# Later slots for the head-output transpose and the output projection in the head-attention schedule

A Trainium2 kernel in raw Bass, reviewed for correctness before it was run.

## The reference

~~~python
import numpy as np
import jax
import jax.numpy as jnp
def _softmax(x, axis=-1):
    return jax.nn.softmax(x, axis=axis)
def _gelu(x):
    return jax.nn.gelu(x, approximate=True)
def _silu(x):
    return jax.nn.silu(x)
def _sigmoid(x):
    return jax.nn.sigmoid(x)
def _layernorm(x, axis=-1, eps=1e-05):
    m = jnp.mean(x, axis=axis, keepdims=True)
    v = jnp.var(x, axis=axis, keepdims=True)
    return (x - m) / jnp.sqrt(v + eps)
def _scatter_add(tgt, idx, src, axis=0):
    return tgt.at[idx].add(src)
def _segment_sum(src, seg, n):
    return jax.ops.segment_sum(src, seg, n)
kernel_name = 'mk_macaron_d1_jaxref_r8_df00b2'
def setup_inputs(seed: int=0):
    np.random.seed(seed)
    _w = jnp.asarray
    def _L0_attn_setup():
        import jax, jax.numpy as jnp
        import numpy as np
        D_MODEL = 128
        key = jax.random.key(seed)
        k1, k2, k3, k4 = jax.random.split(key, 4)
        B, T, D, E = (8, 256, 128, 128)
        x = jax.random.normal(k1, (B, T, D), dtype=jnp.float32)
        Wq = jax.random.normal(k2, (D, E), dtype=jnp.float32) * (1.0 / np.sqrt(D))
        Wk = jax.random.normal(k3, (D, E), dtype=jnp.float32) * (1.0 / np.sqrt(D))
        Wv = jax.random.normal(k4, (D, E), dtype=jnp.float32) * (1.0 / np.sqrt(D))
        return {'x': x, 'Wq': Wq, 'Wk': Wk, 'Wv': Wv}
    _L0_attn_in = _L0_attn_setup()
    def _L0_ffn_setup():
        import jax, jax.numpy as jnp
        import numpy as np
        B, S, H, NH, E, F = (4, 128, 128, 16, 8, 512)
        D = H // NH
        EPS = 1e-05
        def _layernorm(x, g, b):
            mu = jnp.mean(x, axis=-1, keepdims=True)
            var = jnp.var(x, axis=-1, keepdims=True)
            return (x - mu) * jax.lax.rsqrt(var + EPS) * g + b
        key = jax.random.key(seed)
        ks = jax.random.split(key, 16)
        s = 0.02
        return {'x': jax.random.normal(ks[0], (B, S, H), jnp.float32), 'ln1_g': jnp.ones((H,), jnp.float32), 'ln1_b': jnp.zeros((H,), jnp.float32), 'ln2_g': jnp.ones((H,), jnp.float32), 'ln2_b': jnp.zeros((H,), jnp.float32), 'wq': jax.random.normal(ks[1], (H, H), jnp.float32) * s, 'bq': jnp.zeros((H,), jnp.float32), 'wk': jax.random.normal(ks[2], (H, H), jnp.float32) * s, 'bk': jnp.zeros((H,), jnp.float32), 'wv': jax.random.normal(ks[3], (H, H), jnp.float32) * s, 'bv': jnp.zeros((H,), jnp.float32), 'wo': jax.random.normal(ks[4], (H, H), jnp.float32) * s, 'bo': jnp.zeros((H,), jnp.float32), 'gate_w': jax.random.normal(ks[5], (H, E), jnp.float32) * s, 'gate_b': jnp.zeros((E,), jnp.float32), 'w1': jax.random.normal(ks[6], (E, H, F), jnp.float32) * s, 'b1': jnp.zeros((E, F), jnp.float32), 'w2': jax.random.normal(ks[7], (E, F, H), jnp.float32) * s, 'b2': jnp.zeros((E, H), jnp.float32)}
    _L0_ffn_in = _L0_ffn_setup()
    _d = {'L0_attn_x': _L0_attn_in['x'], 'L0_attn_Wq': _L0_attn_in['Wq'], 'L0_attn_Wk': _L0_attn_in['Wk'], 'L0_attn_Wv': _L0_attn_in['Wv'], 'L0_ffn_ln1_g': _L0_ffn_in['ln1_g'], 'L0_ffn_ln1_b': _L0_ffn_in['ln1_b'], 'L0_ffn_ln2_g': _L0_ffn_in['ln2_g'], 'L0_ffn_ln2_b': _L0_ffn_in['ln2_b'], 'L0_ffn_wq': _L0_ffn_in['wq'], 'L0_ffn_bq': _L0_ffn_in['bq'], 'L0_ffn_wk': _L0_ffn_in['wk'], 'L0_ffn_bk': _L0_ffn_in['bk'], 'L0_ffn_wv': _L0_ffn_in['wv'], 'L0_ffn_bv': _L0_ffn_in['bv'], 'L0_ffn_wo': _L0_ffn_in['wo'], 'L0_ffn_bo': _L0_ffn_in['bo'], 'L0_ffn_gate_w': _L0_ffn_in['gate_w'], 'L0_ffn_gate_b': _L0_ffn_in['gate_b'], 'L0_ffn_w1': _L0_ffn_in['w1'], 'L0_ffn_b1': _L0_ffn_in['b1'], 'L0_ffn_w2': _L0_ffn_in['w2'], 'L0_ffn_b2': _L0_ffn_in['b2']}
    _x0 = _d['L0_attn_x']
    _d['L0_attn_x'] = jax.random.normal(jax.random.fold_in(jax.random.key(seed), 1), (4, 512, 128), dtype=_x0.dtype)
    del _x0
    return _d
def reference(L0_attn_x, L0_attn_Wq, L0_attn_Wk, L0_attn_Wv, L0_ffn_ln1_g, L0_ffn_ln1_b, L0_ffn_ln2_g, L0_ffn_ln2_b, L0_ffn_wq, L0_ffn_bq, L0_ffn_wk, L0_ffn_bk, L0_ffn_wv, L0_ffn_bv, L0_ffn_wo, L0_ffn_bo, L0_ffn_gate_w, L0_ffn_gate_b, L0_ffn_w1, L0_ffn_b1, L0_ffn_w2, L0_ffn_b2):
    def _L0_attn_ref(x, Wq, Wk, Wv):
        import jax, jax.numpy as jnp
        import numpy as np
        D_MODEL = 128
        T = x.shape[1]
        Q = x @ Wq
        K = x @ Wk
        V = x @ Wv
        scale = 1.0 / jnp.sqrt(jnp.asarray(D_MODEL, dtype=x.dtype))
        w = jnp.einsum('bte,bse->bts', Q, K) * scale
        causal = jnp.tril(jnp.ones((T, T), dtype=bool))
        w = jnp.where(causal, w, -jnp.inf)
        w = jax.nn.softmax(w, axis=-1)
        return w @ V
    def _L0_ffn_ref(x, ln1_g, ln1_b, ln2_g, ln2_b, wq, bq, wk, bk, wv, bv, wo, bo, gate_w, gate_b, w1, b1, w2, b2):
        import jax, jax.numpy as jnp
        import numpy as np
        B, S, H, NH, E, F = (4, 128, 128, 16, 8, 512)
        D = H // NH
        EPS = 1e-05
        def _layernorm(x, g, b):
            mu = jnp.mean(x, axis=-1, keepdims=True)
            var = jnp.var(x, axis=-1, keepdims=True)
            return (x - mu) * jax.lax.rsqrt(var + EPS) * g + b
        b, s, h = x.shape
        hn = _layernorm(x, ln1_g, ln1_b)
        q = (hn @ wq + bq).reshape(b, s, NH, D).transpose(0, 2, 1, 3)
        k = (hn @ wk + bk).reshape(b, s, NH, D).transpose(0, 2, 1, 3)
        v = (hn @ wv + bv).reshape(b, s, NH, D).transpose(0, 2, 1, 3)
        scores = jnp.einsum('bhqd,bhkd->bhqk', q, k) / jnp.sqrt(jnp.float32(D))
        attn = jax.nn.softmax(scores, axis=-1)
        o = jnp.einsum('bhqk,bhkd->bhqd', attn, v)
        o = o.transpose(0, 2, 1, 3).reshape(b, s, h)
        x = x + (o @ wo + bo)
        hn2 = _layernorm(x, ln2_g, ln2_b).reshape(-1, h)
        logits = hn2 @ gate_w + gate_b
        idx = jnp.argmax(logits, axis=-1)
        mid = jax.nn.relu(jnp.einsum('th,ehf->etf', hn2, w1) + b1[:, None, :])
        y = jnp.einsum('etf,efh->eth', mid, w2) + b2[:, None, :]
        moe = y[idx, jnp.arange(hn2.shape[0])]
        return x + moe.reshape(b, s, h)
    x = L0_attn_x
    x = x + 0.5 * _L0_ffn_ref(_layernorm(x, axis=-1), L0_ffn_ln1_g, L0_ffn_ln1_b, L0_ffn_ln2_g, L0_ffn_ln2_b, L0_ffn_wq, L0_ffn_bq, L0_ffn_wk, L0_ffn_bk, L0_ffn_wv, L0_ffn_bv, L0_ffn_wo, L0_ffn_bo, L0_ffn_gate_w, L0_ffn_gate_b, L0_ffn_w1, L0_ffn_b1, L0_ffn_w2, L0_ffn_b2)
    x = x + _L0_attn_ref(_layernorm(x, axis=-1), L0_attn_Wq, L0_attn_Wk, L0_attn_Wv)
    x = x + 0.5 * _L0_ffn_ref(_layernorm(x, axis=-1), L0_ffn_ln1_g, L0_ffn_ln1_b, L0_ffn_ln2_g, L0_ffn_ln2_b, L0_ffn_wq, L0_ffn_bq, L0_ffn_wk, L0_ffn_bk, L0_ffn_wv, L0_ffn_bv, L0_ffn_wo, L0_ffn_bo, L0_ffn_gate_w, L0_ffn_gate_b, L0_ffn_w1, L0_ffn_b1, L0_ffn_w2, L0_ffn_b2)
    return x
_drawn_inputs = setup_inputs
def setup_inputs(seed=0):
    import zlib
    import numpy as np
    out = dict(_drawn_inputs(seed))
    spreads = {'L0_ffn_ln1_g': (1.0, 0.6),
     'L0_ffn_ln1_b': (0.0, 0.8),
     'L0_ffn_ln2_g': (1.0, 0.2),
     'L0_ffn_ln2_b': (0.0, 0.403),
     'L0_ffn_bq': (0.0, 0.8),
     'L0_ffn_bk': (0.0, 0.8),
     'L0_ffn_bv': (0.0, 0.442),
     'L0_ffn_bo': (0.0, 0.1),
     'L0_ffn_gate_b': (0.0, 0.1),
     'L0_ffn_b1': (0.0, 0.45),
     'L0_ffn_b2': (0.0, 0.1)}
    factors = {'L0_ffn_wq': 8.0, 'L0_ffn_wk': 8.0, 'L0_ffn_wv': 7.476, 'L0_ffn_wo': 3.194}
    for name, (base, spread) in spreads.items():
        noise = np.random.default_rng([zlib.crc32(name.encode()), seed]).standard_normal(out[name].shape)
        drawn = base * np.exp(spread * noise) if base else spread * noise
        out[name] = jnp.asarray(drawn.astype(out[name].dtype))
    for name, factor in factors.items():
        out[name] = (out[name] * factor).astype(out[name].dtype)
    return out
~~~

## The kernel before

This version passed the check below.

Parts that the change does not touch are left out, as marked.

~~~python
from contextlib import ExitStack
import numpy as np
import concourse.bass as bass
from concourse import mybir
F32 = mybir.dt.float32
BF16 = mybir.dt.bfloat16
I32 = mybir.dt.int32
U32 = mybir.dt.uint32
ALU = mybir.AluOpType
ACT = mybir.ActivationFunctionType
AX = mybir.AxisListType
P = 128
B, T = 4, 512
TT = T // P
NT = B * TT
NH, HD = 16, 8
E, F = 8, 512
FC = F // P
EPS = 1e-5
GROUP = 4
GROUPS = NH // GROUP
PARTS = 3
Q_PART = (0, 0, 0, 1, 1, 2)
K_PART = (0, 1, 2, 0, 1, 0)
RUNS = ((0, 3), (3, 2), (5, 1))
STACK = len(Q_PART) * HD
HALF = P // 2
PAIRS = GROUP // 2
UNITS = TT * PAIRS
LAYER_GROUPS = B * GROUPS
LAYER_UNITS = LAYER_GROUPS * UNITS
LEAD = 14
SLOTS = 2 * GROUPS
VW = HD + 1
TILES = NT + E - 1
COLS = TILES + TILES % 2
LDQK = 4
STORED = 2 * len(RUNS) * 16
_AT, _W = {}, 0
for _name, _n in (("ident", P), ("wq", P), ("wk", P), ("wv", P), ("wo", P), ("aq", P), ("ak", P), ("av", P),
                  ("bv", P), ("bo", P), ("causal", P), ("before", P), ("ones", P), ("gate_w", E), ("gate_b", E),
                  ("g1", 1), ("b1", 1), ("g2", 1), ("b2", 1), ("bq", 1), ("bk", 1), ("iota", E),
                  ("row", 1), ("dump", COLS), ("base", E),
                  ("upto", E * E), ("tops", E), ("tile", COLS), ("starts", COLS * E)):
    _AT[_name] = (_W, _W + _n)
    _W += _n
PARAMS = _W
DEEP = 6
SUMS = (2, 7, 2, 2)
THROUGH = 2
APART, ALONE = (6, 3, 4, 5), (7, 7, 7, 7)
ROW = P + 4
REGION = 16
BLOCKS = E * REGION + E - 1
CLEAR = BLOCKS * ROW // 12
ROUTED = ((0, 12), (12, NT))
EW = F + FC * P + FC + P
NEXT = {(2, 2): 0, (3, 2): 1, (4, 2): 2}
PREPARED = len(NEXT)
def stat_number(layer, rows, b):
    return (layer * 3 + ("x", "ffn", "attn").index(rows)) * B + b + 1
def prep_banks(layer, b):
    if layer == 0:
        return 2, 3, 4, 5
    return ALONE if b < THROUGH else APART
def uses(i):
    return len(range(i % DEEP, TILES, DEEP))
def filled_by(layer, j):
    return 16 * (layer * uses(j % DEEP) + j // DEEP + 1)
class Tally:
    def __init__(self, sem):
        self.sem, self.n = sem, 0
    def add(self, ins, by=1):
        ins.then_inc(self.sem, by)
        self.n += by
        return ins
    def now(self):
        return self.n
def ring_entries():
    order = {}
    def put(*key):
        order[key] = len(order)
    def maxima(e):
        for r in range(2):
            put("max", e, r)
    for e in range(LEAD):
        maxima(e)
        if e == UNITS + 2:
            put("mT", 0)
    for e in range(LAYER_UNITS):
        g, u = divmod(e, UNITS)
        if e + LEAD < LAYER_UNITS:
            maxima(e + LEAD)
        if u == MT_AT and g + 1 < LAYER_GROUPS:
            put("mT", g + 1)
        if u == HEADS_AT and g:
            put("oT", g - 1)
        if u == OUT_AT and g and g % GROUPS == 0:
            put("OT", g // GROUPS - 1)
        if u == WO_AT and g > 1 and g % GROUPS == 1:
            put("wo", g // GROUPS - 1)
        if e in ROWS_AT:
            put("uT", ROWS_AT.index(e))
        if e == LOGITS_AT:
            put("lg", 0)
        if e == RANKS_AT:
            put("rk", 0)
    put("oT", LAYER_GROUPS - 1)
    put("OT", B - 1)
    put("wo", B - 1)
    put("uT", B - 1)
    put("lg", 1)
    put("rk", 1)
    return order
FREE_AT = LAYER_UNITS - LEAD
ROWS_AT, LOGITS_AT, RANKS_AT = (FREE_AT + 2, FREE_AT + 3, FREE_AT + 4), FREE_AT + 7, FREE_AT + 11
MT_AT, HEADS_AT, OUT_AT, WO_AT = 4, 5, 7, 1
RING = ring_entries()
PER = len(RING)
RING_BANKS = (0, 1, 7)
ORDER = list(RING)
BY_ACT = {("OT", b) for b in range(B)} | {("mT", g) for g in range(LAYER_GROUPS)} | {("uT", B - 1)}
DVE_READ = {key: sum(o not in BY_ACT for o in ORDER[:r + 1]) for key, r in RING.items()}
DPER = PER - len(BY_ACT)
def program(nc, x, params, experts, out):
    with ExitStack() as ctx:
        def sb(name, shape, dt=F32):
            return ctx.enter_context(nc.sbuf_tensor(name, shape, dt))
        def sem(name):
            return ctx.enter_context(nc.semaphore(name))
        q_dram = nc.dram_tensor("q_stacks", (B, NH, STACK, T), BF16).ap()
        k_dram = nc.dram_tensor("k_stacks", (B, NH, STACK, T), BF16).ap()
        x_dram = nc.dram_tensor("expert_in", (BLOCKS * P, ROW), F32).ap()
        y_dram = nc.dram_tensor("expert_out", ((NT + COLS) * P, P), F32).ap()
        par = sb("par", [P, PARAMS])
        X = sb("X", [P, NT, P])
        U = sb("U", [P, NT, P])
        N = sb("N", [P, NT, ROW])
        Nb = sb("Nb", [P, 2, TT, P])
        Y = sb("Y", [P, NT, P])
        stats = sb("stats", [P, NT, 6])
        mv = sb("mv", [P, NT, 2])
        rstd = sb("rstd", [P, NT, 1])
        nhalf = sb("nhalf", [P, NT])
        shift = sb("shift", [P, NT])
        twice = sb("twice", [P, NT, 1])
        hT = sb("hT", [P, 2, T])
        rest = sb("rest", [P, 2, 2, T])
        parts = sb("parts", [P, 2, 2, PARTS, T], BF16)
        Vall = sb("Vall", [P, B, TT * NH * VW])
        Qs = [sb(f"Qs{i}", [P, NH // 2, T], BF16) for i in range(2)]
        Ks = [sb(f"Ks{i}", [P, NH // 2, T], BF16) for i in range(2)]
        M = sb("M", [P, 2, TT, GROUP])
        Mr = sb("Mr", [P, TT, GROUP])
        zero = sb("zero", [P, TT, GROUP])
        Mp = sb("Mp", [P, 2, TT, 2, PARTS, PAIRS], BF16)
        MT = sb("MT", [PARTS * GROUP, 2, T], BF16)
        Pb = sb("Pb", [P, 8, 2, T])
        oS = sb("oS", [P, 2, T])
        rden = sb("rden", [P, TT, GROUP, 1])
        O = sb("O", [P, TT, P])
        OT = sb("OT", [P, T])
        tmp = sb("tmp", [P, TT, P])
        yt = sb("yt", [P, DEEP, P])
        xt = sb("xt", [P, DEEP, ROW])
        xT = [sb(f"xT{i}", [P, P]) for i in range(2)]
        mid = [sb(f"mid{i}", [P, FC, P]) for i in range(2)]
        identb = sb("identb", [P, P], BF16)
        causalb = sb("causalb", [P, P], BF16)
        onesb = sb("onesb", [PARTS, T], BF16)
        beforeb = sb("beforeb", [P, P], BF16)
        allb = sb("allb", [P, P], BF16)
        gateW = sb("gateW", [P, E])
        gateC = sb("gateC", [P, 1, E])
        gateB = sb("gateB", [P, 1, E])
        L = sb("L", [P, NT, E])
# ... lines 177 to 197 left out
        W = [flat[:, i * EW:(i + 1) * EW] for i in range(DEEP)]
# ... lines 199 to 205 left out
        PS = ctx.enter_context(nc.psum_tensor("PS", [P, 8, T], F32))
# ... lines 207 to 209 left out
        S = {n: sem(n) for n in (
# ... lines 211 to 234 left out
        def _(sp):
# ... lines 236 to 247 left out
            def load_stacks(layer, g):
                b, m0 = g // GROUPS, g % GROUPS * PAIRS
                for r in range(2):
                    for src, to in ((q_dram, Qs[b % 2]), (k_dram, Ks[b % 2])):
                        v = src[b, :, :, :].rearrange("(m r) s t -> r s m t", r=2)[r, :, m0:m0 + PAIRS, :]
                        sp.dma_start(to[r * HALF:r * HALF + STACK, m0:m0 + PAIRS, :], v).then_inc(S[f"qk_loaded{g % SLOTS}"], 16)
            def load_max(layer, g):
                b, m0 = g // GROUPS, g % GROUPS * PAIRS
                sp.wait_ge(S["maxT_ready"], layer * LAYER_GROUPS + g + 1)
                for r in range(2):
# ... lines 258 to 268 left out
            for layer in range(2):
# ... lines 270 to 285 left out
                for i in range(2):
                    sp.wait_ge(S[f"parts_stored{i}"], STORED * 2 * (layer + 1))
                load_stacks(layer, GROUPS)
                for g in range(LAYER_GROUPS):
                    load_max(layer, g)
                    ahead = g + GROUPS + 1
                    if ahead < LAYER_GROUPS:
                        if ahead >= SLOTS:
# ... lines 294 to 323 left out
        def _(pool):
# ... lines 325 to 383 left out
            for layer in range(2):
# ... lines 385 to 388 left out
                for g in range(LAYER_GROUPS):
                    split_max(layer, g)
                    if g % GROUPS == 1:
                        residual_rows(layer, g // GROUPS)
                for b in range(B - 1):
                    inverse_deviations(layer, "ffn", b)
# ... lines 395 to 408 left out
        def _(pe):
# ... lines 410 to 456 left out
            def stage_heads(layer):
# ... lines 458 to 473 left out
                def maxima(e):
                    g, u = divmod(e, UNITS)
                    p, c = divmod(u, TT)
                    b, m = g // GROUPS, g % GROUPS * PAIRS + p
                    if u == 0:
                        pe.wait_ge(S[f"qk_loaded{g % SLOTS}"], 16 * LDQK * (layer * 2 + g // SLOTS + 1))
# ... lines 480 to 492 left out
                def scores(e):
                    g, u = divmod(e, UNITS)
                    kc, p = divmod(u, PAIRS)
                    b, m = g // GROUPS, g % GROUPS * PAIRS + p
                    if u == 0:
                        pe.wait_ge(S[f"max_loaded{g % 2}"], 16 * 2 * (layer * LAYER_GROUPS // 2 + g // 2 + 1))
# ... lines 499 to 504 left out
                def values(g, kc, half):
                    b, q = g // GROUPS, slice(half * (T // 2), (half + 1) * (T // 2))
                    if half == 0:
                        pe.wait_ge(S["exp_done"], layer * LAYER_UNITS + g * UNITS + PAIRS * (kc + 1) + 2)
                        if kc == 0:
                            pe.wait_ge(S["o_read"], layer * LAYER_GROUPS + g)
                    for j in range(GROUP):
                        p, r = divmod(j, 2)
                        h = g % GROUPS * GROUP + j
                        v0 = (kc * NH + h) * VW
                        last = mm(PS[32 * j:32 * j + VW, 6, q], Vall[:, b, v0:v0 + VW], Pb[:, PAIRS * kc + p, r, q],
# ... lines 516 to 524 left out
                def outputs_T(b):
                    s = free_bank(("OT", b))
                    pe.wait_ge(S["ring_read"], emptied(layer, ("oT", GROUPS * (b + 1) - 1)))
                    for c in range(TT):
                        last = nc.tensor.transpose(PS[:, s, c * P:(c + 1) * P], O[:, c, :], ident)
# ... lines 530 to 539 left out
                    for c in range(TT):
                        last = nc.tensor.transpose(PS[:, s, c * P:(c + 1) * P], U[:, b * TT + c, :], ident)
                    last.then_inc(S["ring_full"], 1)
                def logits(part):
                    s = free_bank(("lg", part))
                    t0, t1 = ROUTED[part]
                    for t in range(t0, t1):
                        b, c = divmod(t, TT)
                        if c == 0 and part:
                            pe.wait_ge(S["hT2_ready"], layer + 1)
                        elif c == 0:
                            pe.wait_ge(S["ring_read"], emptied(layer, ("uT", b)))
                        last = mm(PS[:, s, (t - t0) * E:(t - t0 + 1) * E], hT2[:, b, c * P:(c + 1) * P], gateW[:, :],
                                  start=True, stop=True)
                    last.then_inc(S["ring_full"], 1)
                def ranks(part):
                    s = free_bank(("rk", part))
                    t0, t1 = ROUTED[part]
                    n = t1 - t0 + part
                    full = PS[:, s, 0:n * E]
                    mm(full, allb[:, :], hot[:, NT:NT + 1, :].to_broadcast([P, n, E]), start=True, stop=False)
                    for t in range(t0):
                        mm(full, allb[:, :], hot[:, t:t + 1, :].to_broadcast([P, n, E]), start=False, stop=False)
                    pe.wait_ge(S["hot_ready"], layer * 2 + part + 1)
                    for t in range(t0, t0 + n - 1):
                        k = t - t0 + 1
                        mm(PS[:, s, k * E:n * E], allb[:, :], hot[:, t:t + 1, :].to_broadcast([P, n - k, E]), start=False, stop=False)
                    mm(PS[:, s, 0:(t1 - t0) * E], beforeb[:, :], hot[:, t0:t1, :].rearrange("p t e -> p (t e)"),
                       start=False, stop=True).then_inc(S["ring_full"], 1)
                if layer == 0:
                    pe.wait_ge(S["gates_read"], 1)
                else:
                    pe.wait_ge(S["a_v_read"], B)
                    pe.wait_ge(S["a_o_read"], B)
                for e in range(LEAD):
                    maxima(e)
                    if e == 1:
                        turn_rows(layer, B - 1)
                    if e == 2:
                        project_in(layer, B - 1, 0)
                        project_in(layer, B - 1, 1)
                    if e == 3:
                        project_v(layer, B - 1)
                    if e == UNITS + 2:
                        max_columns(0)
                if layer == 0:
                    pe.wait_ge(S["k_ones"], 64)
                pe.wait_ge(S["rests_ready"], 2 * B * (layer + 1))
                pe.wait_ge(S["v_read"], B * (layer + 1))
                for e in range(LAYER_UNITS):
                    g, u = divmod(e, UNITS)
                    scores(e)
                    if e + LEAD < LAYER_UNITS:
                        maxima(e + LEAD)
                    if g and u == 0:
                        values(g - 1, 2, 1)
                    if g and u == 1:
                        values(g - 1, 3, 0)
                    if u == WO_AT and g > 1 and g % GROUPS == 1:
                        project(g // GROUPS - 1)
                    if g and u == 2:
                        values(g - 1, 3, 1)
                    if u == MT_AT and g + 1 < LAYER_GROUPS:
                        max_columns(g + 1)
                    if u == 4:
                        values(g, 0, 0)
                    if u == 5:
                        values(g, 0, 1)
                        values(g, 1, 0)
                    if u == HEADS_AT and g:
                        head_rows(g - 1)
                    if u == 6:
                        values(g, 1, 1)
                    if u == 7:
                        values(g, 2, 0)
                    if u == OUT_AT and g and g % GROUPS == 0:
                        outputs_T(g // GROUPS - 1)
                    if e in ROWS_AT:
                        rows_T(ROWS_AT.index(e))
                    if e == LOGITS_AT:
                        logits(0)
                    if e == RANKS_AT:
                        ranks(0)
                values(LAYER_GROUPS - 1, 2, 1)
                values(LAYER_GROUPS - 1, 3, 0)
                values(LAYER_GROUPS - 1, 3, 1)
                head_rows(LAYER_GROUPS - 1)
                outputs_T(B - 1)
                project(B - 1)
                rows_T(B - 1)
                logits(1)
                ranks(1)
            def stage_experts(layer):
                done = layer * TILES
                def turn(j):
                    i = j % DEEP
                    pe.wait_ge(S[f"xt_loaded{i}"], filled_by(layer, j))
                    nc.tensor.transpose(PS[:, j % 2, 0:P], xt[:, i, 0:P], ident).then_inc(S["xt_full"], 1)
                def hidden(j):
                    i = j % DEEP
                    pe.wait_ge(S[f"w_loaded{i}"], filled_by(layer, j))
                    pe.wait_ge(S["xT_ready"], done + j + 1)
                    for c in range(FC):
                        last = mm(PS[:, 2 + j % 2, c * P:(c + 1) * P], W[i][:, c * P:(c + 1) * P], xT[j % 2][:, :],
                                  start=True, stop=True)
                    last.then_inc(S["mid_full"], 1)
                def result(j):
                    i = j % DEEP
                    pe.wait_ge(S["y_ready"], done + j + 1)
                    pe.wait_ge(S["mid_ready"], done + j + 1)
                    for c in range(FC):
                        last = mm(PS[:, 4 + j % 2, 0:P], mid[j % 2][:, c, :], W[i][:, F + c * P:F + (c + 1) * P],
                                  start=(c == 0), stop=(c == FC - 1))
                    last.then_inc(S["y_full"], 1)
                pe.wait_ge(S["ring_read"], (layer + 1) * DPER)
                turn(0)
                turn(1)
                hidden(0)
                for j in range(1, TILES):
                    if j + 1 < TILES:
                        turn(j + 1)
                    hidden(j)
                    result(j - 1)
                result(TILES - 1)
            def stage_attention():
                def front(b, c):
                    hb = hT[:, b % 2, :]
                    if c == 0:
                        pe.wait_ge(S["a_rows"], b + 1)
                        if b:
                            pe.wait_ge(S["a_qk_read"], 2 * b)
                        for t in range(TT):
                            last = nc.tensor.transpose(PS[:, 0, t * P:(t + 1) * P], Nb[:, b % 2, t, :], ident)
                        last.then_inc(S["a_hT_filled"], 1)
# ... lines 674 to 750 left out
        def _(act):
# ... lines 752 to 776 left out
            def mids(layer, b):
                for j in range(2):
                    act.wait_ge(S["rests_ready"], 2 * (layer * B + b) + j + 1)
                    activation(parts[:, b % 2, j, 1, :], rest[:, b % 2, j, :], ACT.Copy).then_inc(S["mids_ready"], 1)
            def stage_prep(layer):
                if layer == 0:
                    rows(0, 0)
                    turned(0, 0)
                    rows(0, 1)
                    firsts(0, 0, 0)
                    firsts(0, 0, 1)
                    turned(0, 1)
                    mids(0, 0)
                    rows(0, 2)
                    firsts(0, 1, 0)
                    firsts(0, 1, 1)
                else:
                    firsts(1, 1, 0)
                    firsts(1, 1, 1)
                    rows(1, 2)
                turned(layer, 2)
                mids(layer, 1)
                rows(layer, 3)
                firsts(layer, 2, 0)
                firsts(layer, 2, 1)
                turned(layer, 3)
                mids(layer, 2)
                firsts(layer, 3, 0)
                firsts(layer, 3, 1)
                mids(layer, 3)
            def stage_heads(layer):
                def turned_max(g):
                    act.wait_ge(S["ring_full"], filled(layer, ("mT", g)))
                    activation(MT[:, g % 2, :], PS[0:PARTS * GROUP, ring_bank(("mT", g)), :].bitcast(BF16)[:, 0:T],
                               ACT.Copy).then_inc(S["maxT_ready"], 1)
                def take_heads(g):
                    act.wait_ge(S["pv_done"], 2 + (layer * LAYER_GROUPS + g + 1) * TT)
                    activation(oS[:, g % 2, :], PS[:, 6, :], ACT.Copy).then_inc(S["o_read"], 1)
                def outputs_T(b):
                    act.wait_ge(S["ring_full"], filled(layer, ("OT", b)))
                    activation(OT[:, :], PS[:, ring_bank(("OT", b)), :], ACT.Copy).then_inc(S["OT_ready"], 1)
                turned_max(0)
                for e in range(LAYER_UNITS):
                    g, u = divmod(e, UNITS)
                    act.wait_ge(S["scores_full"], layer * LAYER_UNITS + e + 1)
                    if g and u % PAIRS == 0:
                        act.wait_ge(S["pv_done"], 2 + (layer * LAYER_GROUPS + g - 1) * TT + u // PAIRS + 1)
                    activation(Pb[:, u, :, :], PS[:, 2 + 2 * (u % 2):4 + 2 * (u % 2), :], ACT.Exp,
                               scale=float(HD) ** -0.5).then_inc(S["exp_done"], 1)
                    if layer == 0 and u == 0 and 0 < g <= 12:
                        if g == 1:
                            act.wait_ge(S["y_zero"], 1)
                        act.dma_start(x_rows[:, (g - 1) * CLEAR:g * CLEAR], Y[:, :, :].rearrange("p t d -> p (t d)")[:, 0:CLEAR])\
                            .then_inc(S["cleared"], 16)
                    if u == 2 and g:
                        take_heads(g - 1)
                    if u == MT_AT and g + 1 < LAYER_GROUPS:
                        turned_max(g + 1)
                    if u == OUT_AT and g and g % GROUPS == 0:
                        outputs_T(g // GROUPS - 1)
                take_heads(LAYER_GROUPS - 1)
                outputs_T(B - 1)
                act.wait_ge(S["ring_full"], filled(layer, ("uT", B - 1)))
                activation(hT2[:, B - 1, :], PS[:, ring_bank(("uT", B - 1)), :], ACT.Copy).then_inc(S["hT2_ready"], 1)
            def stage_experts(layer):
                for j in range(TILES):
                    act.wait_ge(S["mid_full"], layer * TILES + j + 1)
                    for c in range(FC):
                        last = activation(mid[j % 2][:, c, :], PS[:, 2 + j % 2, c * P:(c + 1) * P], ACT.Relu,
                                          bias=W[j % DEEP][:, 2 * F + c:2 * F + c + 1])
                    last.then_inc(S["mid_ready"], 1)
            def stage_attention():
                def front(b, c):
                    if c == 0:
                        act.wait_ge(S["a_hT_filled"], b + 1)
                        activation(hT[:, b % 2, :], PS[:, 0, :], ACT.Copy).then_inc(S["a_hT_ready"], 1)
                        return
                    act.wait_ge(S["a_qkv_full"], b * 3 + c)
                    if c == 1:
                        activation(AT_q[b % 2], PS[:, 1, :], ACT.Copy, scale=float(P) ** -0.5).then_inc(S["a_qk_read"], 1)
                    elif c == 2:
                        activation(AT_k[b % 2], PS[:, 0, :], ACT.Copy).then_inc(S["a_qk_read"], 1)
                    else:
                        activation(N[:, b * TT:(b + 1) * TT, 0:P], PS[:, 1, :].rearrange("p (t d) -> p t d", d=P), ACT.Copy).then_inc(S["a_v_read"], 1)
                for c in range(TT):
                    front(0, c)
                for s in range(B + 1):
                    for c in range(TT):
                        if s < B:
                            w = (c + 1) * P
                            act.wait_ge(S["a_max"], s * TT + c + 1)
                            activation(AT_p[s % 2][:, c, 0:w], PS[:, 3 + c % 2, 0:w], ACT.Exp, bias=amx[:, s % 2, c:c + 1],
                                       accum_out=asum[:, s, c:c + 1]).then_inc(S["a_exp"], 1)
                        if s and c == TT - 1:
                            act.wait_ge(S["a_pT_full"], (s - 1) * TT + c + 1)
                            activation(AT_pT[c % 2], PS[:, 5 + c % 2, :], ACT.Copy).then_inc(S["a_pT3_read"], 1)
                        if s < B - 1:
                            front(s + 1, c)
                        if (s, c) == (2, 3):
                            rows(1, 0)
                        if (s, c) == (3, 3):
                            turned(1, 0)
                            rows(1, 1)
                        if (s, c) == (4, 0):
                            firsts(1, 0, 0)
                        if (s, c) == (4, 1):
                            firsts(1, 0, 1)
                        if (s, c) == (4, 2):
                            mids(1, 0)
                        if (s, c) == (4, 3):
                            turned(1, 1)
            for layer in range(2):
                stage_prep(layer)
                stage_heads(layer)
                stage_experts(layer)
                if layer == 0:
                    stage_attention()
        @block.vector
        def _(dve):
# ... lines 896 to 951 left out
            def stage_heads(layer):
# ... lines 953 to 976 left out
                def normalise_heads(g):
# ... lines 978 to 981 left out
                    link(dve, step, v.reciprocal(rden[:, :, :, :], bank[:, :, :, HD:HD + 1]))
                    h0 = (g % GROUPS) * GROUP * HD
                    v.tensor_tensor(O[:, :, h0:h0 + GROUP * HD].rearrange("p c (j d) -> p c j d", d=HD),
                                    bank[:, :, :, 0:HD], rden[:, :, :, :].to_broadcast([P, TT, GROUP, HD]),
# ... lines 986 to 1007 left out
                    dve.wait_ge(S["ring_full"], filled(layer, ("lg", part)))
                    dve.wait_ge(S["rstd_ready"], stat_number(layer, "ffn", t1 // TT - 1))
                    v.tensor_tensor(Lp, bank, L2p, ALU.subtract).then_inc(S["ring_read"], 1)
                    dve.wait_ge(S["ring_read"], emptied(layer, ("lg", part)))
                    link(dve, step, v.tensor_tensor(Lp, Lp, rstd[:, t0:t1, :].to_broadcast(each), ALU.mult))
                    link(dve, step, v.tensor_tensor(Lp, Lp, gateB[:, :, :].to_broadcast(each), ALU.add))
                    link(dve, step, v.tensor_reduce(mx[:, t0:t1, 0], Lp, AX.X, ALU.max))
                    link(dve, step, v.tensor_tensor(L2p, Lp, mxp.to_broadcast(each), ALU.is_equal))
                    link(dve, step, v.tensor_tensor(Lp, L2p, io, ALU.mult))
                    link(dve, step, v.tensor_reduce(mx[:, t0:t1, 0], Lp, AX.X, ALU.min))
                    v.tensor_tensor(hot[:, t0:t1, :], io, mxp.to_broadcast(each), ALU.is_equal).then_inc(S["hot_ready"], 1)
                def place(part):
                    t0, t1 = ROUTED[part]
                    rank = PS[:, ring_bank(("rk", part)), 0:(t1 - t0) * E].rearrange("p (t e) -> p t e", e=E)
                    dve.wait_ge(S["hot_ready"], layer * 2 + part + 1)
                    dve.wait_ge(S["ring_full"], filled(layer, ("rk", part)))
                    link(dve, step, v.tensor_tensor(src[:, t0:t1, :], rank, hot[:, t0:t1, :], ALU.mult))
                    if part == 0:
                        dve.sem_inc(S["ring_read"], 1)
                    link(dve, step, v.tensor_reduce(slotf[:, t0:t1], src[:, t0:t1, :], AX.X, ALU.add))
                    v.tensor_copy(slotu[:, t0:t1], slotf[:, t0:t1]).then_inc(S["slots_ready"], 1)
                def tile_table():
                    spread = [P, COLS, E]
                    count = PS[:, ring_bank(("rk", 1)), TT * E:(TT + 1) * E]
                    step.add(v.tensor_scalar(nti[:, :], count, 1.0 / P, (P - 1.0) / P - 0.498, ALU.mult, ALU.add))
                    link(dve, step, v.tensor_copy(limit[:, 0:E], count))
                    dve.sem_inc(S["ring_read"], 1)
                    link(dve, step, v.tensor_copy(nt[:, :], nti[:, :]))
                    link(dve, step, v.tensor_tensor(lowers[:, :, :], nt[:, :].unsqueeze(1).to_broadcast([P, E, E]),
                                                    pr("upto").rearrange("p (a b) -> p a b", b=E), ALU.mult))
                    step.add(v.tensor_reduce(ends[:, :], lowers[:, :, :], AX.X, ALU.add))
                    link(dve, step, v.tensor_tensor(skip[:, :], pr("tops"), nt[:, :], ALU.subtract))
                    link(dve, step, v.tensor_tensor(passed[:, :, :], pr("starts").rearrange("p (j e) -> p j e", e=E),
                                                    ends[:, :].unsqueeze(1).to_broadcast(spread), ALU.is_ge))
                    link(dve, step, v.tensor_tensor(jumps[:, :, :], passed[:, :, :], skip[:, :].unsqueeze(1).to_broadcast(spread), ALU.mult))
                    link(dve, step, v.tensor_reduce(blockf[:, :], jumps[:, :, :], AX.X, ALU.add))
                    link(dve, step, v.tensor_tensor(blockf[:, :], blockf[:, :], pr("tile"), ALU.add))
                    v.tensor_scalar(blocki[:, :], blockf[:, :], 0.0, float(BLOCKS - 1), ALU.max, ALU.min).then_inc(S["blocks_ready"], 1)
                    link(dve, step, v.tensor_tensor(step_up[:, :], limit[:, 1:E + 1], limit[:, 0:E], ALU.subtract))
                    link(dve, step, v.tensor_tensor(jumps[:, :, :], passed[:, :, :], step_up[:, :].unsqueeze(1).to_broadcast(spread), ALU.mult))
                    link(dve, step, v.tensor_reduce(lastf[:, :], jumps[:, :, :], AX.X, ALU.add))
                    link(dve, step, v.scalar_tensor_tensor(lastf[:, :], blockf[:, :], float(P), lastf[:, :], ALU.mult, ALU.subtract))
                    link(dve, step, v.tensor_scalar(lastf[:, :], lastf[:, :], pr("row"), limit[:, 0:1], ALU.add, ALU.subtract))
                    link(dve, step, v.scalar_tensor_tensor(dump[:, :], lastf[:, :], 0.0, pr("dump"), ALU.is_ge, ALU.mult))
                for e in range(LEAD):
                    row_max(e)
                    if e == 1:
                        thirds(layer, 2)
                    if e == 2:
                        prepare(layer, 3)
                    if e == 3:
                        thirds(layer, 3)
                for e in range(LAYER_UNITS):
                    g, u = divmod(e, UNITS)
                    if e + LEAD < LAYER_UNITS:
                        row_max(e + LEAD)
                    if u == HEADS_AT and g:
                        normalise_heads(g - 1)
                    if u == WO_AT and g > 1 and g % GROUPS == 1:
                        project(g // GROUPS - 1)
                    if e == FREE_AT:
                        for b in range(B - 1):
                            dve.wait_ge(S["ring_read"], emptied(layer, ("wo", b)))
                            statistics(layer, "ffn", b, U)
                    if e in ROWS_AT:
                        take_rows(ROWS_AT.index(e))
                    if e == ROWS_AT[-1]:
                        means(0)
                        rows(0)
                    if e == LOGITS_AT:
                        choose(0)
                        rows(1)
                        rows(2)
                    if e == RANKS_AT:
                        place(0)
                normalise_heads(LAYER_GROUPS - 1)
                project(B - 1)
                dve.wait_ge(S["ring_read"], emptied(layer, ("wo", B - 1)))
                statistics(layer, "ffn", B - 1, U)
                means(1)
                choose(1)
                rows(B - 1)
                place(1)
                tile_table()
            def stage_experts(layer):
                done = layer * TILES
                for b in range(B):
                    t = slice(b * TT, (b + 1) * TT)
                    add_half(X[:, t, :], U[:, t, :])
                def turned(j):
                    dve.wait_ge(S["xt_full"], done + j + 1)
                    step.add(v.tensor_tensor(tok_out[:, j:j + 1], xt[:, j % DEEP, P:P + 1], dump[:, j:j + 1], ALU.max))
                    v.tensor_scalar(xT[j % 2][:, :], PS[:, j % 2, 0:P], pr("g2"), pr("b2"), ALU.mult, ALU.add).then_inc(S["xT_ready"], 1)
                def result(j):
                    i = j % DEEP
                    if layer * uses(i) + j // DEEP:
                        dve.wait_ge(S[f"y_stored{i}"], 16 * (layer * uses(i) + j // DEEP))
                    dve.wait_ge(S["y_full"], done + j + 1)
                    v.tensor_tensor(yt[:, i, :], PS[:, 4 + j % 2, 0:P], W[i][:, 2 * F + FC:EW], ALU.add).then_inc(S["y_ready"], 1)
                turned(0)
                turned(1)
                for j in range(TILES):
                    if j + 2 < TILES:
                        turned(j + 2)
                    result(j)
            def add_half(dst, src):
                return v.scalar_tensor_tensor(dst.rearrange("p t d -> p (t d)"), src.rearrange("p t d -> p (t d)"), 0.5,
                                              dst.rearrange("p t d -> p (t d)"), ALU.mult, ALU.add)
            def finish_ffn(layer, b):
                dve.wait_ge(S[f"y_loaded{b}"], 16 * (layer + 1))
                t = slice(b * TT, (b + 1) * TT)
                add_half(X[:, t, :], Y[:, t, :]).then_inc(S["ffn_done"], 1)
            def stage_attention():
                def updated(b):
                    finish_ffn(0, b)
                    dve.wait_ge(S["ffn_done"], b + 1)
                    statistics(0, "attn", b, X)
# ... lines 1125 to 1169 left out
def kernel(**inputs):
# ... lines 1171 to 1208 left out
    aps = [nc.dram_tensor(n, v.shape, F32, kind="ExternalInput").ap() for n, v in arrays.items()]
    out = nc.dram_tensor("out", (B * T, P), F32, kind="ExternalOutput").ap()
# ... lines 1211 to 1214 left out
~~~

## The change

The head-attention stage interleaves each batch's output transpose (`OT`) and `wo` projection with the score, exp and value work of later groups, through a three-bank PSUM ring. The change moves the transpose to unit 3 of the second group after a batch ends. It moves the projection to unit 3 of the third group and the head rows to unit 6. This gives each step's inputs more time to arrive, so that PE and ACT do not wait at those points. The ring order and the three engine loops are all updated to the same conditions.

~~~diff
--- before.py
+++ after.py
@@ -94,11 +94,11 @@
         if u == MT_AT and g + 1 < LAYER_GROUPS:
             put("mT", g + 1)
         if u == HEADS_AT and g:
             put("oT", g - 1)
-        if u == OUT_AT and g and g % GROUPS == 0:
+        if u == OUT_AT and g > 1 and g % GROUPS == 1:
             put("OT", g // GROUPS - 1)
-        if u == WO_AT and g > 1 and g % GROUPS == 1:
+        if u == WO_AT and g > 2 and g % GROUPS == 2:
             put("wo", g // GROUPS - 1)
         if e in ROWS_AT:
             put("uT", ROWS_AT.index(e))
         if e == LOGITS_AT:
@@ -113,9 +113,9 @@
     put("rk", 1)
     return order
 FREE_AT = LAYER_UNITS - LEAD
 ROWS_AT, LOGITS_AT, RANKS_AT = (FREE_AT + 2, FREE_AT + 3, FREE_AT + 4), FREE_AT + 7, FREE_AT + 11
-MT_AT, HEADS_AT, OUT_AT, WO_AT = 4, 5, 7, 1
+MT_AT, HEADS_AT, OUT_AT, WO_AT = 4, 6, 3, 3
 RING = ring_entries()
 PER = len(RING)
 RING_BANKS = (0, 1, 7)
 ORDER = list(RING)
@@ -594,9 +594,9 @@
                     if g and u == 0:
                         values(g - 1, 2, 1)
                     if g and u == 1:
                         values(g - 1, 3, 0)
-                    if u == WO_AT and g > 1 and g % GROUPS == 1:
+                    if u == WO_AT and g > 2 and g % GROUPS == 2:
                         project(g // GROUPS - 1)
                     if g and u == 2:
                         values(g - 1, 3, 1)
                     if u == MT_AT and g + 1 < LAYER_GROUPS:
@@ -611,9 +611,9 @@
                     if u == 6:
                         values(g, 1, 1)
                     if u == 7:
                         values(g, 2, 0)
-                    if u == OUT_AT and g and g % GROUPS == 0:
+                    if u == OUT_AT and g > 1 and g % GROUPS == 1:
                         outputs_T(g // GROUPS - 1)
                     if e in ROWS_AT:
                         rows_T(ROWS_AT.index(e))
                     if e == LOGITS_AT:
@@ -831,9 +831,9 @@
                     if u == 2 and g:
                         take_heads(g - 1)
                     if u == MT_AT and g + 1 < LAYER_GROUPS:
                         turned_max(g + 1)
-                    if u == OUT_AT and g and g % GROUPS == 0:
+                    if u == OUT_AT and g > 1 and g % GROUPS == 1:
                         outputs_T(g // GROUPS - 1)
                 take_heads(LAYER_GROUPS - 1)
                 outputs_T(B - 1)
                 act.wait_ge(S["ring_full"], filled(layer, ("uT", B - 1)))
@@ -1062,9 +1062,9 @@
                     if e + LEAD < LAYER_UNITS:
                         row_max(e + LEAD)
                     if u == HEADS_AT and g:
                         normalise_heads(g - 1)
-                    if u == WO_AT and g > 1 and g % GROUPS == 1:
+                    if u == WO_AT and g > 2 and g % GROUPS == 2:
                         project(g // GROUPS - 1)
                     if e == FREE_AT:
                         for b in range(B - 1):
                             dve.wait_ge(S["ring_read"], emptied(layer, ("wo", b)))
~~~

## The check

The check is the build for the chip, then a run in the instruction-level simulator with its race detector on. The run must end, and the outputs must be finite and agree with the reference within bounds. The ways it can end:

A. it passes
B. a data race: two accesses to the same memory (SBUF, PSUM or DRAM) that nothing orders, a PSUM bank conflict among them
C. a semaphore race: a wait that different increments can meet, or an increment or clear that is not ordered with a wait and can change what the wait sees
D. deadlock or hang: instructions wait on each other for ever, whether the build finds the cycle, the simulator stops, or the run times out
E. NaN or inf turns up in an output or on the way
F. wrong values: finite, but they differ from the reference by more than the check allows
G. a read of memory that was never written or still holds another tile's data, or an access out of bounds
H. the build refuses the kernel: no space, an operand or instruction that the hardware rules do not allow, or a check of the builder such as low-precision accumulation
I. the chip stops the program with an error

## The review, before the run

**Constants.** `TT` = 4, `PAIRS` = 2 and `UNITS` = 8. `LAYER_GROUPS` = 16 and `LAYER_UNITS` = 128. With `LEAD` = 14, `FREE_AT` = 114, which is g=14, u=2. `ROWS_AT` is 116, 117, 118, `LOGITS_AT` is 121 and `RANKS_AT` is 125.

**New positions.**
- `OT` for batches 0, 1, 2 is at g = 5, 9, 13 with u=3, so e = 43, 75, 107.
- `wo` for batches 0, 1, 2 is at g = 6, 10, 14 with u=3, so e = 51, 83, 115.
- `oT(g-1)` is at u=6 of g.

**Ring order against PE order.** `OUT_AT` and `WO_AT` are both 3 but fall in different groups, so no unit carries both. In each unit PE issues maxima, then the single extra entry, as `ring_entries` lists them. At e=116 and e=118 `mT` and `oT` precede `uT` in both. DVE visits its entries in the same order. Safe.

**Buffer O.** `normalise_heads(3)` now runs at g=4, u=6. `outputs_T(0)` follows at g=5, u=3, behind `emptied(layer, ("oT", GROUPS * (b + 1) - 1))`. The next write to O is `normalise_heads(4)` at g=5, u=6. PE fills that `oT` entry after the transposes, so waiting for its bank also covers the reuse of O. Safe.

**Buffer OT.** ACT writes it at g=5 and PE reads it at g=6. The next write, at g=9, waits for a `ring_full` that PE raises after the earlier projection. Safe.

**ACT at u=3.** It waits for `("OT", b)` after its own exp of that unit. PE needs no later exp before `outputs_T`. No cycle there.

**oS.** It is double-buffered. `take_heads(g-1)` at u=2 precedes `head_rows(g-1)` at u=6. Safe.

**Pool.** `residual_rows(layer, b)` comes at g = 4b+1, still ahead of `project(b)`. Its body is not shown. A later projection weakens no order that was in place for the same batch.

**Least trusted place: the DVE block at `FREE_AT`.** The change does not touch it:

`if e == FREE_AT:` / `for b in range(B - 1):` / `dve.wait_ge(S["ring_read"], emptied(layer, ("wo", b)))`

At e=114 it demands that `wo` of batches 0, 1 and 2 has been read. The only reader of those entries is DVE itself, in `project(g // GROUPS - 1)`. Batch 2's read was at g=13, u=1, e=105, nine units before `FREE_AT`. It is now at g=14, u=3, e=115, one unit after it.

Counts for layer 0, taking only entries outside `BY_ACT`:
- At e=114 DVE has read all 256 maxima entries, since the look-ahead ended at e=113.
- It has read `oT(0)` to `oT(12)`, which is 13 entries.
- It has read `wo(0)` and `wo(1)`, which is 2 entries.
- `ring_read` therefore stands at 271.
- `wo(2)` is the next DVE entry, so `emptied(0, ("wo", 2))` is 272.

The body of `emptied` is not shown, but `choose` fixes its meaning. It increments `ring_read` on reading `lg` and at once waits for `emptied(layer, ("lg", part))`, so the value includes that entry's own read. Every visible increment of `ring_read` is on DVE, and ACT's reads raise other semaphores.

DVE therefore waits for an increment that stands later in its own in-order stream. The waits for b=0 and b=1 pass and the wait for b=2 never does.

PE can still fill `wo(2)`. The entries after it are `mT(15)`, `uT(0)` and `uT(1)`, so `uT(1)` needs the bank that `wo(2)` occupies, and PE stalls there at the latest. ACT then starves on `scores_full`. The run stops in layer 0.

**Earlier failures.** No race, unwritten read or builder rule was found ahead of this point. Shapes, dtypes and numerics are unchanged.

Chances: A 2%, B 1%, C 1%, D 94%, E 0%, F 1%, G 0%, H 1%, I 0%.

Forecast: D

## The result

The version deadlocked.

~~~text
DeadlockException: Deadlock detected!
simulate(): machine quiescent with 15 timeline(s) still parked — deadlock:
  core 0 I-1709: parked on SemWait { wait: SyncWait { sync_type: semaphore, id: 112, ant_name: Some("stat_done"), wait_mode: sem_ge_imm, wait_value: Some(7), wait_reg: None }, receive_overhead_ns: 35 }
  core 0 I-1711: parked on DeviceAcquire { device: Engine { engine: Pool, component: WAIT_STAGE }, role: OTHER, parts: DeviceParts { mask: 65535, mode: 0 } }
  core 0 I-1714: parked on DeviceAcquire { device: Engine { engine: Pool, component: WAIT_STAGE }, role: OTHER, parts: DeviceParts { mask: 65535, mode: 0 } }
  core 0 I-235: parked on SemWait { wait: SyncWait { sync_type: semaphore, id: 155, ant_name: Some("blocks_ready"), wait_mode: sem_ge_imm, wait_value: Some(1), wait_reg: None }, receive_overhead_ns: 0 }
  core 0 I-3972: parked on SemWait { wait: SyncWait { sync_type: semaphore, id: 135, ant_name: Some("ring_read"), wait_mode: sem_ge_imm, wait_value: Some(272), wait_reg: None }, receive_overhead_ns: 12 }
  core 0 I-7397: parked on SemWait { wait: SyncWait { sync_type: semaphore, id: 142, ant_name: Some("scores_full"), wait_mode: sem_ge_imm, wait_value: Some(119), wait_reg: None }, receive_overhead_ns: 4 }
  core 0 I-8890: parked on SemWait { wait: SyncWait { sync_type: semaphore, id: 135, ant_name: Some("ring_read"), wait_mode: sem_ge_imm, wait_value: Some(272), wait_reg: None }, receive_overhead_ns: 7 }
  core 0 I-8891: parked on DeviceAcquire { device: Engine { engine: DVE, component: WAIT_STAGE }, role: OTHER, parts: DeviceParts { mask: 65535, mode: 0 } }
  core 0 I-8892: parked on DeviceAcquire { device: Engine { engine: DVE, component: WAIT_STAGE }, role: OTHER, parts: DeviceParts { mask: 65535, mode: 0 } }
  core 0 I-8893: parked on DeviceAcquire { device: Engine { engine: DVE, component: WAIT_STAGE }, role: OTHER, parts: DeviceParts { mask: 65535, mode: 0 } }
  core 0 I-8895: parked on DeviceAcquire { device: Engine { engine: DVE, component: WAIT_STAGE }, role: OTHER, parts: DeviceParts { mask: 65535, mode: 0 } }
  core 0 I-8896: parked on DeviceAcquire { device: Engine { engine: DVE, component: WAIT_STAGE }, role: OTHER, parts: DeviceParts { mask: 65535, mode: 0 } }
  core 0 I-8897: parked on DeviceAcquire { device: Engine { engine: DVE, component: WAIT_STAGE }, role: OTHER, parts: DeviceParts { mask: 65535, mode: 0 } }
  core 0 I-8898: parked on DeviceAcquire { device: Engine { engine: DVE, component: WAIT_STAGE }, role: OTHER, parts: DeviceParts { mask: 65535, mode: 0 } }
[cut]
~~~

## The repair

A later version passed the same check. Against the failing version:

~~~diff
--- before.py
+++ after.py
@@ -106,19 +106,19 @@
         if e == RANKS_AT:
             put("rk", 0)
     put("oT", LAYER_GROUPS - 1)
     put("OT", B - 1)
     put("wo", B - 1)
     put("uT", B - 1)
     put("lg", 1)
     put("rk", 1)
     return order
-FREE_AT = LAYER_UNITS - LEAD
+FREE_AT = LAYER_UNITS - LEAD + 1
 ROWS_AT, LOGITS_AT, RANKS_AT = (FREE_AT + 2, FREE_AT + 3, FREE_AT + 4), FREE_AT + 7, FREE_AT + 11
 MT_AT, HEADS_AT, OUT_AT, WO_AT = 4, 6, 3, 3
 RING = ring_entries()
 PER = len(RING)
 RING_BANKS = (0, 1, 7)
 ORDER = list(RING)
 BY_ACT = {("OT", b) for b in range(B)} | {("mT", g) for g in range(LAYER_GROUPS)} | {("uT", B - 1)}
 DVE_READ = {key: sum(o not in BY_ACT for o in ORDER[:r + 1]) for key, r in RING.items()}
 DPER = PER - len(BY_ACT)
~~~

## Why

**The fault.** The change moves the `wo` read to a later loop trip but leaves in place a DVE wait that requires the last of those reads. The moved line is

`if u == WO_AT and g > 2 and g % GROUPS == 2:` / `project(g // GROUPS - 1)`

The waiting lines are

`if e == FREE_AT:` / `for b in range(B - 1):` / `dve.wait_ge(S["ring_read"], emptied(layer, ("wo", b)))`

with `FREE_AT = LAYER_UNITS - LEAD` = 128 - 14 = 114.

**Code order on DVE.** Before the change, `project(2)` ran at g=13, u=1, which is e=105. The waiter at e=114 came nine trips later. After the change, `project(2)` runs at g=14, u=3, which is e=115. The waiter at e=114 now stands one trip ahead of the read it waits for. Both are in DVE's single instruction stream. Every increment of `ring_read` in the printed code is also on DVE, so nothing else shown can raise it.

**The number 272.** `DVE_READ` counts ring entries outside `BY_ACT`. When DVE reaches e=114 it has read:
- 256 maxima, since the look-ahead ends at e=113
- 13 entries `oT(0)` to `oT(12)`
- `wo(0)` and `wo(1)`

That makes 271. `wo(2)` is the 272nd, and the message shows a wait on `ring_read` for 272 (I-8890), followed by instructions parked in DVE's wait stage.

**The other parked engines.**
- `stat_done` is awaited at 7, and `stat_number(0, "ffn", 2)` = 3 + 4 = 7 with b + 1 = 3 added to 1·4. So the statistics for b=0 and b=1 were evidently taken, and only the third pass of the waiting loop stuck. Pool's `inverse_deviations` for b=2 is the natural owner of that wait.
- The second wait for 272 (I-3972) fits PE. The ring order is `wo(2)`, `mT(15)`, `uT(0)`, `uT(1)`. With three banks, `uT(1)` needs the one that holds `wo(2)`. PE asks for it at the end of trip e=117, after `scores(117)`.
- `scores_full` has then reached 118. ACT in trip e=118 waits for 119, as printed.

PE and ACT are therefore stuck behind DVE. The cycle itself is DVE waiting on its own later instruction.

**The repair.** It changes one line: `FREE_AT = LAYER_UNITS - LEAD + 1`, which is 115. In the DVE loop the `WO_AT` test precedes the `FREE_AT` test. Within trip 115, `project(2)` is now issued first and the wait after it. The increment precedes the waiter in code, so this cures the fault and does not merely silence the check.

`ROWS_AT`, `LOGITS_AT` and `RANKS_AT` are derived from `FREE_AT` and move to 117–119, 122 and 126, still inside the 128 trips. The ring list, PE and DVE all use these names, so they stay in step. Their move is not what breaks the cycle. Moving only the DVE block to 115 would leave it ahead of `ROWS_AT[0]` = 116 and should also end the wait (not run).

**Not settled.** The bodies of `emptied`, `free_bank`, DVE's `project` and `inverse_deviations` are left out. Their meaning is read from the use sites and from the values 272, 119 and 7. The message does not name the engine of each semaphore wait, and its tail is cut. The owner of the `blocks_ready` wait is not shown. That semaphore is raised in `tile_table`, which DVE never reached.

## On a chip

A chip would hang as well: VectorE's queue is strict FIFO (the Trainium skill, "PSUM — Partial Sum Buffer"), and the increment stands behind the wait. The skill's "Debugging Trainium Hangs" names unsatisfiable semaphore waits as a usual cause of kernel hangs, which end in a runtime timeout. No chip run is shown.

## The review in hindsight

The forecast was right in letter and cause. The deciding step was to turn positions into trip numbers and set them against a line outside the diff: "It is now at g=14, u=3, e=115, one unit after it." The awaited count of 272 matched the message, which does not print the standing 271. The claim that the waits for b=0 and b=1 pass also held, as the parked wait for `stat_done` at 7 bears out.

The review's account of PE was also right: `uT(1)` needs the bank that `wo(2)` occupies, and ACT starves on `scores_full`.

One sentence was loose. "In each unit PE issues maxima, then the single extra entry" is contradicted by the next sentence, where e=116 and e=118 each carry two extra entries. The order within those trips was checked, so nothing hung on it. The review did not predict that Pool would park too, which is a consequence and not a separate fault.

## What to carry to other kernels

When a change delays a step in a hand-placed schedule, list every wait that needs that step, including waits in lines the diff does not touch, and compare trip numbers. On one in-order engine, a wait that cannot be met without that engine's own later increment can never be met, even if the increment stands only a single trip later. Where both fall in the same trip, the order of the `if` statements decides. Check the last instance first: here b=0 and b=1 had room to spare and only b=2 crossed the line.
